# A change to a kernel

A Trainium2 kernel in Tile for eight cores. Each change is traced through the code before it is run; then its result is given, and at the end why.

## The inputs

From the reference program:

~~~python
kernel_name = 'mk_rec_standalone_d1_rec_r8_39ea29'
_drawn_inputs = setup_float32
def setup_float32(seed: int=0):
    np.random.seed(seed)
    _w = jnp.asarray
    def _rec_inputs():
        import jax
        import jax.numpy as jnp
        _rk = jax.random.key(0)
        r_features = jax.random.uniform(jax.random.fold_in(_rk, 1), (512, 2, 5128), jnp.float32, 0.0, 1)
        r_stm = 0.00782532 + 1.00527 * jax.random.normal(jax.random.fold_in(_rk, 2), (512, 2, 1), jnp.float32)
        return (r_features, r_stm)
    r_features, r_stm = _rec_inputs()
    def _L0_rec_setup():
        import jax, jax.numpy as jnp
        import numpy as np
        B, P, NUM_FEATURES, M = (512, 2, 5128, 512)
        key = jax.random.key(0)
        ks = jax.random.split(key, 8)
        return {'features': jax.random.uniform(ks[0], (B, P, NUM_FEATURES), dtype=jnp.float32), 'stm': jax.random.normal(ks[1], (B, P, 1), dtype=jnp.float32), 'W_ft': jax.random.normal(ks[2], (M, NUM_FEATURES), dtype=jnp.float32) * 0.01, 'b_ft': jax.random.normal(ks[3], (M,), dtype=jnp.float32) * 0.01, 'W1': jax.random.normal(ks[4], (32, 2 * M), dtype=jnp.float32) * 0.05, 'b1': jax.random.normal(ks[5], (32,), dtype=jnp.float32) * 0.05, 'W2': jax.random.normal(ks[6], (1, 32), dtype=jnp.float32) * 0.1, 'b2': jax.random.normal(ks[7], (1,), dtype=jnp.float32) * 0.1}
    _L0_rec_all = _L0_rec_setup()
    _L0_rec_in = {k: v for k, v in _L0_rec_all.items() if k in ('W_ft', 'b_ft', 'W1', 'b1', 'W2', 'b2')}
    del _L0_rec_all
    return {'r_features': r_features, 'r_stm': r_stm, 'L0_rec_W_ft': _L0_rec_in['W_ft'], 'L0_rec_b_ft': _L0_rec_in['b_ft'], 'L0_rec_W1': _L0_rec_in['W1'], 'L0_rec_b1': _L0_rec_in['b1'], 'L0_rec_W2': _L0_rec_in['W2'], 'L0_rec_b2': _L0_rec_in['b2']}
def setup_float32(seed=0):
    import zlib
    import numpy as np
    out = dict(_drawn_inputs(seed))
    spreads = {}
    factors = {'L0_rec_b_ft': 2.8}
    for name, (base, spread) in spreads.items():
        noise = np.random.default_rng([zlib.crc32(name.encode()), seed]).standard_normal(out[name].shape)
        drawn = base * np.exp(spread * noise) if base else spread * noise
        out[name] = jnp.asarray(drawn.astype(out[name].dtype))
    for name, factor in factors.items():
        out[name] = (out[name] * factor).astype(out[name].dtype)
    return out
def setup_inputs():
    return {k: jnp.asarray(v).astype(jnp.bfloat16) for k, v in setup_float32(0).items()}
~~~

## The kernel

This version passes the check below.

~~~python
from concourse import bass, mybir
from concourse.libnrt import (
    PhysicalAddress,
    get_dma_mask_from_physical,
    logical_to_physical_core_id,
)
from concourse.masks import make_identity
CHIP = 8
NODE = 128
AX = ("core_a", "core_b", "hbm")
KT = 5
FS = 641
PAIRS = [("A", 6), ("B", 4), ("C", 2)]
STEP = {2 * _j + _s: (_n, _q, _s) for _j, (_n, _q) in enumerate(PAIRS) for _s in range(2)}
STEP |= {6 + _h: ("s", 1, _h) for _h in range(2)}
QW, QO = 256, 96
LEAD = (0, 0, 0, QO)
def input_shard_spec():
    return {
        "L0_rec_W_ft": (None, AX),
        "r_stm": (AX, None, None),
    }
def _mask(src, dst, n):
    free = get_dma_mask_from_physical(src, dst)
    eng = [e for e in range(16) if free >> e & 1][:n]
    return sum(1 << e for e in eng), len(eng)
def kernel(tc, ins, outs):
    nc = tc.nc
    bf = mybir.dt.bfloat16
    f32 = mybir.dt.float32
    A = mybir.AluOpType
    ET = mybir.EngineType
    F = mybir.ActivationFunctionType
    X, W = ins["r_features"], ins["L0_rec_W_ft"]
    Xr = X[:, :, :].rearrange("b p f -> (b p) f")
    out = outs[0]
    with (
        tc.sbuf_pool(name="s", bufs=1) as pool,
        tc.psum_pool(name="ring", bufs=4) as ring,
        tc.psum_pool(name="pone", bufs=1) as pone,
    ):
        wn = [pool.tile([128, FS], bf, name=f"wn{mb}") for mb in range(4)]
        xn = pool.tile([128, 640], bf, name="xn")
        xa = pool.tile([128, 4, QO + QW], bf, name="xa")
        xp = {n: pool.tile([128, j, QO + QW], bf, name=f"xp{n}") for n, j in (("B0", 4), ("B1", 4), ("C", 8))}
        xb = pool.tile([128, 4, QO + QW], bf, name="xb")
        xo = pool.tile([128, 640], bf, name="xo")
        wt = pool.tile([128, KT, 512], bf, name="wt")
        xt = [pool.tile([128, KT, 128], bf, name=f"xt{i}") for i in range(8)]
        part = [pool.tile([128, 512], bf, name=f"part{s}") for s in range(6)]
        part += [pool.tile([128, 256], bf, name=f"part6{h}") for h in range(2)]
        recv = {f"{n}{j}": pool.tile([128, 512], bf, name=f"recv{n}{j}") for n, _ in PAIRS for j in range(2)}
        recv |= {f"s{h}": pool.tile([128, 256], bf, name=f"recvs{h}") for h in range(2)}
        sums = {n: pool.tile([128, 512], bf, name=f"sum{n}") for n in ("A", "B", "AB", "AC", "all")}
        ident = pool.tile([128, 128], bf, name="ident")
        diag = pool.tile([128, 128], bf, name="diag")
        junk = pool.tile([128, 512], bf, name="junk")
        xlt = pool.tile([9, 128], bf, name="xlt")
        stm_b = pool.tile([9, 128], bf, name="stm_b")
        xl9 = pool.tile([128, 128], bf, name="xl9")
        wl9 = pool.tile([128, 512], bf, name="wl9")
        wlr = pool.tile([1, 512], bf, name="wlr")
        stm_c = pool.tile([128, 1], bf, name="stm_c")
        stm_f = pool.tile([128, 1], f32, name="stm_f")
        w1n = pool.tile([128, 8, 32], bf, name="w1n")
        w1t = pool.tile([128, 8, 32], bf, name="w1t")
        b1r = pool.tile([1, 32], bf, name="b1r")
        b2r = pool.tile([64, 1], bf, name="b2r")
        w1s = pool.tile([128, 8, 32], bf, name="w1s")
        w2c = pool.tile([128, 32], bf, name="w2c")
        drop = pool.tile([64, 32], f32, name="drop")
        drops = pool.tile([64, 1], f32, name="drops")
        top = pool.tile([64, 33], f32, name="top")
        rise = [pool.tile([1, 33], bf, name=f"rise{j}") for j in range(2)]
        ones = pool.tile([1, 64], bf, name="ones")
        warm = pool.tile([1, 64], bf, name="warm")
        l1 = [pool.tile([128, 128], bf, name=f"l1{h}") for h in range(4)]
        l2w = pool.tile([64, 33], f32, name="l2w")
        res = pool.tile([64, 1], bf, name="res")
        gat = nc.dram_tensor("gat", [8, 64], bf)
        bank = [pone.tile([128, 512], f32, name=f"bank{h}") for h in range(4)]
        red = [t[:, 0:128] for t in bank]
        with tc.manual_schedule(engines={ET.PE, ET.DVE, ET.Activation, ET.SP, ET.Pool}):
            make_identity(nc, ident[:])
            nc.vector.memset(junk[:], 0.0)
            nc.vector.memset(ones[:], 1.0)
            nc.vector.memset(wl9[:], 0.0)
            def xor(p, s):
                return (p | s) - (p & s)
            def quarters(dst, row, n, qs=range(4), eng=nc.sync, p=None):
                for i in qs:
                    eng.dma_start(
                        out=dst[32 * i : 32 * i + 32, :, QO - LEAD[i] : QO - LEAD[i] + QW],
                        in_=Xr[bass.ds(row(p), n), bass.ds(p * FS + 160 * i - LEAD[i], QW)].rearrange(
                            "(j b) c -> b j c", b=32
                        ),
                    )
            def row(i):
                _, q, s = STEP[i]
                return (lambda p: xor(p, 1) * 128) if i == 6 else (lambda p: (6 - (p & 6) if q == 6 else xor(p & 6, q)) * 128 + 128 * s)
            pidp = nc.gpsimd.partition_id()
            quarters(xa, row(1), 128, [3], nc.gpsimd, pidp)
            quarters(xp["B0"], row(2), 128, range(2, 4), nc.gpsimd, pidp)
            quarters(xp["B1"], row(3), 128, range(2, 4), nc.gpsimd, pidp)
            quarters(xp["C"], row(4), 256, range(2, 4), nc.gpsimd, pidp)
            stm = ins["r_stm"][:, :, :].rearrange("b p o -> (b p o)")
            with tc.collective(
                replica_groups=[list(range(8))],
                shared_outs=[r[:] for r in recv.values()] + [gat[:], wl9[0:8, :]],
                sems=6,
            ) as cc:
                nc.vector.memset(xlt[:], 1.0)
                def load_w(mb, eng):
                    eng.dma_start(out=wn[mb][:], in_=W[128 * mb : 128 * mb + 128, :])
                load_w(0, nc.sync)
                load_w(1, nc.scalar)
                load_w(2, nc.scalar)
                nc.scalar.dma_start(out=stm_c[:], in_=stm.unsqueeze(1))
                pid = nc.sync.partition_id()
                f0 = pid * FS
                nc.sync.dma_start(out=xn[:], in_=Xr[bass.ds(row(0)(pid), 128), bass.ds(f0, 640)])
                nc.vector.memset(xl9[:], 0.0)
                nc.scalar.copy(warm[:], ones[:])
                nc.vector.memset(wn[3][:, 0:512], 0.0)
                load_w(3, nc.scalar)
                quarters(xa, row(1), 128, range(3), p=pid)
                quarters(xp["B0"], row(2), 128, range(2), p=pid)
                quarters(xp["B1"], row(3), 128, range(2), p=pid)
                quarters(xp["C"], row(4), 256, range(2), p=pid)
                quarters(xb, row(6), 128, p=pid)
                nc.sync.dma_start(out=xo[:], in_=Xr[bass.ds(pid * 128, 128), bass.ds(f0, 640)])
                nc.sync.dma_start(out=stm_b[:], in_=stm.unsqueeze(0).to_broadcast([9, 128]))
                nc.sync.dma_start(
                    out=xlt[0:8, :], in_=Xr[bass.ds(pid * 128, 128), 640 : 8 * FS : FS].rearrange("n r -> r n")
                )
                w1v = ins["L0_rec_W1"][:, :].rearrange("n (c i a) -> i n c a", i=4, a=32)
                nc.gpsimd.dma_start(out=wlr[:], in_=W[:, 640:641].rearrange("m o -> o m"))
                nc.gpsimd.dma_start(out=wl9[8:9, :], in_=ins["L0_rec_b_ft"][:].unsqueeze(0))
                for i in range(4):
                    nc.sync.dma_start(out=w1n[32 * i : 32 * i + 32], in_=w1v[i])
                for h in range(2):
                    nc.sync.dma_start(
                        out=w2c[64 * h : 64 * h + 64], in_=ins["L0_rec_W2"][:, :].to_broadcast([64, 32])
                    )
                nc.sync.dma_start(out=b1r[:], in_=ins["L0_rec_b1"][:].unsqueeze(0))
                nc.sync.dma_start(out=b2r[:], in_=ins["L0_rec_b2"][:].unsqueeze(0).to_broadcast([64, 1]))
                idle = ring.tile([128, 512], f32, name="acc")
                for w in (512, 512, 512, 512, 128):
                    nc.tensor.matmul(idle[:, 0:w], lhsT=junk[:, 0:128], rhs=junk[:, 0:w], start=True, stop=True)
                def transposes(src, dst, spec):
                    v = src[:, 0:640].rearrange("p (c k) -> p k c", k=KT)
                    for t, ks, copy in spec:
                        t = t[:].bitcast(bf)[:, 0 : 128 * len(ks)].rearrange("p (k c) -> p k c", c=128)
                        for k in ks:
                            nc.tensor.transpose(t[:, k - ks[0], :], v[:, k], ident[:])
                        copy(dst[:, ks[0] : ks[-1] + 1, :], t)
                def wcols(mb):
                    return wt[:, :, 128 * mb : 128 * mb + 128]
                def dve_xpose(dst, src):
                    v = src[:, :, QO : QO + 160].rearrange("p j (a k) -> p k j a", k=KT)
                    for k in range(KT):
                        nc.vector.transpose(dst[:, k, :], v[:, k])
                def acc():
                    return ring.tile([128, 512], f32, name="acc")
                def mm(a, i, lo=0, hi=512):
                    for k in range(KT):
                        nc.tensor.matmul(a, lhsT=xt[i][:, k, :], rhs=wt[:, k, lo:hi], start=k == 0, stop=k == KT - 1)
                def into_red(src, lo, dg, mb, last=False):
                    nc.tensor.matmul(
                        red[mb], lhsT=src[:, lo : lo + 128], rhs=dg, start=False, stop=last, skip_group_check=True
                    )
                sem = {n: cc.sems[j] for n, j in zip(recv, (0, 0, 1, 1, 2, 3, 4, 3))}
                cnt = {}
                def send(steps):
                    for arm in tc.SwitchCoreId([ET.Pool], n=2 * NODE):
                        par = arm.node_id_4 & 1
                        rank = arm.logical % CHIP
                        base = arm.logical % NODE - rank
                        src = arm.pa.phys % NODE
                        for i in steps:
                            if i == 3:
                                cc.remote_dma_broadcast_einops(
                                    wl9[0:8, :], wlr[:], remote_sem=sem["A0"], repeat="R p f -> S (R p) f"
                                )
                            n, q, s = STEP[i]
                            if n == "s":
                                to, slot = rank ^ 1, f"s{s}"
                            else:
                                to, slot = ((rank & 6) ^ q) + s, f"{n}{rank & 1}"
                            dst = logical_to_physical_core_id(base + to, par, trn_type="TRN2")
                            pa = PhysicalAddress.from_phys(dst)
                            mask, cnt[slot] = _mask(src, dst, 8 if q & 4 else 16)
                            cc.remote_dma(
                                recv[slot][:], part[i][:], remote_sem=sem[slot],
                                pid=pa.pnc, routing_id=pa.rid, dma_engine_mask=mask,
                            )
                def arrived(*names, more=0, also=()):
                    cc.wait_inc(
                        sem[names[0]], more + sum(cnt[n] for n in names), acquire=[recv[n][:] for n in names] + list(also)
                    )
                def add(dst, x, y):
                    nc.vector.tensor_tensor(dst[:], x[:], y[:], op=A.add)
                vcopy, scopy = nc.vector.tensor_copy, nc.scalar.copy
                lo, hi, full = range(0, 2), range(2, 5), range(0, 5)
                transposes(wn[0], wcols(0), [(bank[0], full, vcopy)])
                transposes(wn[1], wcols(1), [(bank[1], full, scopy)])
                transposes(wn[2], wcols(2), [(bank[2], full, vcopy)])
                transposes(xn, xt[0], [(bank[3], lo, scopy), (bank[0], hi, vcopy)])
                transposes(wn[3], wcols(3), [(bank[1], lo, scopy), (bank[2], hi, vcopy)])
                dve_xpose(xt[1], xa[:])
                a = acc()
                for h in range(2):
                    mm(a[:, 256 * h : 256 * h + 256], 0, 256 * h, 256 * h + 256)
                nc.scalar.copy(part[0][:], a[:])
                dve_xpose(xt[2], xp["B0"][:])
                dve_xpose(xt[3], xp["B1"][:])
                for i in range(1, 4):
                    if i == 3:
                        nc.scalar.copy(stm_f[:], stm_c[:])
                        nc.scalar.activation(diag[:], ident[:], F.Copy, scale=stm_f[:, 0:1])
                    a = acc()
                    mm(a[:], i)
                    nc.scalar.copy(part[i][:], a[:])
                for s in range(2):
                    dve_xpose(xt[4 + s], xp["C"][:, 4 * s : 4 * s + 4, :])
                dve_xpose(xt[6], xb[:])
                for i in range(4, 6):
                    a = acc()
                    mm(a[:], i)
                    nc.scalar.copy(part[i][:], a[:])
                v = xo[:].rearrange("p (c k) -> p k c", k=KT)
                for k in range(KT):
                    t = bank[k // 4][:, 128 * (k % 4) : 128 * (k % 4) + 128]
                    nc.tensor.matmul(t, lhsT=v[:, k], rhs=diag[:], start=True, stop=True)
                scopy(xt[7][:, 0:4, :], bank[0][:].rearrange("p (k c) -> p k c", c=128))
                for h in range(2):
                    a = acc()
                    mm(a[:, 0:256], 6, 256 * h, 256 * h + 256)
                    nc.scalar.copy(part[6 + h][:], a[:, 0:256])
                    if h == 0:
                        scopy(xt[7][:, 4, :], bank[1][:, 0:128])
                nc.scalar.activation(rise[1][:, 0:32], w2c[0:1], F.Relu, scale=-1.0)
                nc.scalar.activation(top[:, 0:32], w2c[0:64], F.Abs)
                nc.scalar.activation(drop[:], w2c[0:64], F.Relu, scale=-1.0, accum_out=drops[:])
                nc.scalar.activation(top[:, 32:33], drops[:], F.Identity, bias=b2r[:, 0:1], scale=-1.0)
                send(range(8))
                arrived("A0", "A1", more=16, also=[wl9[0:8, :]])
                arrived("B0", "B1")
                for n in ("C0", "s0"):
                    arrived(n)
                arrived("C1", "s1")
                for t in part[4:]:
                    nc.gpsimd.memset(t[0:1, 0:1], 0.0)
                nc.gpsimd.memset(rise[0][:, 32:33], 3e38)
                nc.gpsimd.memset(rise[1][:, 32:33], 0.0)
                nc.gpsimd.tensor_tensor(rise[0][:, 0:32], b1r[:], w2c[0:1], op=A.mult)
                add(sums["A"], recv["A0"], recv["A1"])
                nc.vector.tensor_tensor(xl9[0:9, :], xlt[:], stm_b[:], op=A.mult)
                add(sums["B"], recv["B0"], recv["B1"])
                add(sums["AB"], sums["A"], sums["B"])
                nc.vector.transpose(w1t[:].rearrange("p c n -> p (c n)"), w1n[:].rearrange("p c n -> p (c n)"))
                cols = [slice(256 * h, 256 * h + 256) for h in range(2)]
                for c in cols:
                    nc.vector.tensor_tensor(sums["AC"][:, c], sums["AB"][:, c], recv["C0"][:, c], op=A.add)
                for h, c in enumerate(cols):
                    nc.vector.tensor_tensor(sums["all"][:, c], sums["AC"][:, c], recv[f"s{h}"][:], op=A.add)
                    if h == 0:
                        nc.vector.tensor_tensor(
                            w1s[:], w1t[:], w2c[:].unsqueeze(1).to_broadcast([128, 8, 32]), op=A.mult
                        )
                ps2 = acc()[0:64, 0:33]
                def own(mb, ks):
                    for k in ks:
                        nc.tensor.matmul(
                            red[mb], lhsT=wt[:, k, 128 * mb : 128 * mb + 128], rhs=xt[7][:, k, :],
                            start=k == 0, stop=False, skip_group_check=True,
                        )
                def received(mb):
                    into_red(recv["C1"], 128 * mb, diag[:], mb)
                    into_red(sums["all"], 128 * mb, diag[:], mb, True)
                    nc.vector.tensor_scalar(l1[mb][:], red[mb], 0.0, 1.0, op0=A.max, op1=A.min)
                def layer1(mb):
                    for p in range(2):
                        nc.tensor.matmul(
                            ps2[:, 0:32], lhsT=l1[mb][:, p::2], rhs=w1s[:, 4 * p + mb, :],
                            start=False, stop=(mb == 3 and p == 1), skip_group_check=True,
                        )
                for mb in range(3):
                    own(mb, full)
                for mb in range(3):
                    into_red(wl9, 128 * mb, xl9[:], mb)
                own(3, range(0, 3))
                for mb in range(3):
                    received(mb)
                own(3, range(3, 5))
                into_red(wl9, 384, xl9[:], 3)
                received(3)
                for j in range(2):
                    nc.tensor.matmul(ps2, lhsT=ones[:], rhs=rise[j][:], start=j == 0, stop=False, skip_group_check=True)
                for mb in range(4):
                    layer1(mb)
                with nc.allow_low_precision("one rounding of a sum in f32"):
                    nc.vector.scalar_tensor_tensor(
                        l2w[:], ps2, 0.0, top[:], op0=A.max, op1=A.min, accum_out=res[:]
                    )
                for arm in tc.SwitchCoreId([ET.Pool], n=2 * NODE):
                    par = arm.node_id_4 & 1
                    rank = arm.logical % CHIP
                    base = arm.logical % NODE - rank
                    dst = logical_to_physical_core_id(base, par, trn_type="TRN2")
                    pa = PhysicalAddress.from_phys(dst)
                    mask, _ = _mask(arm.pa.phys % NODE, dst, 8)
                    cc.remote_dma(
                        gat[rank : rank + 1, :].rearrange("o n -> n o"), res[:], remote_sem=cc.sems[5],
                        pid=pa.pnc, routing_id=pa.rid, dma_engine_mask=mask,
                    )
                for arm in tc.SwitchCoreId([ET.Pool], n=2 * NODE):
                    if arm.logical % CHIP == 0:
                        cc.wait_inc(cc.sems[5], 64, acquire=[gat[:]])
        with tc.If(pid == 0):
            nc.sync.dma_start(out=out[:, :].rearrange("(r n) o -> r (n o)", r=8), in_=gat[:, :])
~~~

## The check

Each version is built for the chip and then run in the instruction-level simulator with its race detector on. The run must end, and the outputs must be finite and agree with the reference within bounds. A version can fail by a data race, a semaphore race, a deadlock, NaN or inf, wrong values, a read of memory that it has not written, or a refusal by the build. The simulator fills memory that was never written with NaN and refuses most reads of bytes that still belong to an earlier tile. Tile gives a tile its slot at its first write; tiles of one tag take their slots in the order in which the code first writes them, while other ready work may be reordered; a deadlock over slots is found when the kernel is built. The race detector takes semaphore waits and drains, with what follows from them, as order. Queue order serves between TensorE's matmuls and transposes, except in the row-tile case below; on another engine it does not order a compute instruction's write after an earlier compute instruction's read, whatever the distance. It also counts as data races, when nothing orders them, two engines on one PSUM bank and 32-partition quadrant, reads included; two matmuls from different row tiles of one tiling mode into one bank and quadrant; and two Pool instructions in which different Q7 cores both read or both write the same 16 partitions, the cores being counted from each operand's start partition. A wait on an engine's compute instruction covers its earlier compute instructions. Most reads of SBUF or PSUM bytes last written under another tensor's name are refused, padding included.

## Change 1, to the kernel above

~~~diff
--- before.py
+++ after.py
@@ -264,10 +264,6 @@
                     nc.vector.tensor_tensor(sums["AC"][:, c], sums["AB"][:, c], recv["C0"][:, c], op=A.add)
                 for h, c in enumerate(cols):
                     nc.vector.tensor_tensor(sums["all"][:, c], sums["AC"][:, c], recv[f"s{h}"][:], op=A.add)
-                    if h == 0:
-                        nc.vector.tensor_tensor(
-                            w1s[:], w1t[:], w2c[:].unsqueeze(1).to_broadcast([128, 8, 32]), op=A.mult
-                        )
                 ps2 = acc()[0:64, 0:33]
                 def own(mb, ks):
                     for k in ks:
@@ -303,6 +299,7 @@
                     nc.vector.scalar_tensor_tensor(
                         l2w[:], ps2, 0.0, top[:], op0=A.max, op1=A.min, accum_out=res[:]
                     )
+                nc.gpsimd.tensor_tensor(w1s[:], w1t[:], w2c[:].unsqueeze(1).to_broadcast([128, 8, 32]), op=A.mult)
                 for arm in tc.SwitchCoreId([ET.Pool], n=2 * NODE):
                     par = arm.node_id_4 & 1
                     rank = arm.logical % CHIP
~~~

### Trace

1. The diff, in order.
 - Hunk 1 removes, from the `for h, c in enumerate(cols)` loop, the `h == 0` VectorE product into `w1s` [128, 8, 32] bf16, from `w1t` and a broadcast of `w2c`.
 - Hunk 2 adds the same product as `nc.gpsimd.tensor_tensor(w1s[:], w1t[:], ...)`, after the `scalar_tensor_tensor` into `l2w`/`res` and before the Pool `SwitchCoreId` that sends `res`.
 - No tag, shape, bank, semaphore or constant changes.

2. Operands of the added line. `w1s` and `w1t` are [128, 8, 32] bf16 SBUF tiles. `w2c[:].unsqueeze(1).to_broadcast([128, 8, 32])` has partition dim 128, a step of 0 over 8, and 32 columns. All three start at partition 0 and none is in PSUM, so the rule of the Trainium skill's GPSIMD page that this engine has no PSUM access is kept. An elementwise product on Pool already exists: `nc.gpsimd.tensor_tensor(rise[0][:, 0:32], b1r[:], w2c[0:1], op=A.mult)`. The operands are legal.

3. Who writes the inputs? `w1t` is written by `nc.vector.transpose(w1t[:]..., w1n[:]...)`, which stands above the `cols` loops. `w2c` is loaded by two SP DMAs, 64 partitions each, covering 0 to 127. Both writes come earlier in the code than the new line, under their own names. As DVE to Pool and DMA to Pool edges they are tracked, and Tile produces the waits.

4. Neighbours on the queues. On DVE, removing the block leaves add(`all`, h=0), then add(`all`, h=1). These write columns 0:256 and 256:512 of `sums["all"]` and read `recv["s0"]` and `recv["s1"]`; neither touches `w1s`. On Pool, the new line sits between the memsets/`rise[0]` product and the `gat` send. Every Pool operand nearby starts at partition 0 with matching core shares, so no cross-core pairing arises. The send itself needs only `res`.

5. Who reads `w1s`? Only `layer1(mb)`: `rhs=w1s[:, 4 * p + mb, :]`, with `lhsT=l1[mb][:, p::2]`. First trip, mb=0: p=0 reads `w1s[:, 0, :]` and p=1 reads `w1s[:, 4, :]`. Middle, mb=2: slices 2 and 6. Last, mb=3: slices 3 and 7. Over four trips, all eight slices on 128 partitions are read. These calls stand in `for mb in range(4): layer1(mb)`, above the `scalar_tensor_tensor`, and so above the new write.

6. Is there another writer of `w1s` before those reads? The name occurs at its `pool.tile` call, in the removed block, in `layer1`, and now in the added line. No memset and no DMA names it. After hunk 1 nothing writes it ahead of `layer1`.

7. Could the Pool instruction still run first, since engines run independently and Pool might be free early? Dependencies are recorded as the instructions are traced. When the `layer1` matmuls are traced, `w1s` has no earlier write, so they get no wait on Pool. When the Pool product is traced afterwards, it sees earlier readers of the same bytes and becomes a write after a read: it must wait for the matmuls. The recorded edge therefore runs from the matmuls to the product, the opposite of what the values need. No reordering may turn it round.

8. What do the matmuls then read? `w1s` is in a `bufs=1` pool under its own name and has no data. Either the read is refused because the tile has not had its first write, or its bytes are the NaN fill of memory never written. On the second path the NaN would flow into `ps2[:, 0:32]`; but the unwritten read comes before any of that.

9. Could it show as a deadlock instead? The slot is given at the first write, and that write waits for the matmul readers; if the builder made readers wait for a slot, that would be a cycle. The printed lines show no such wait for a reader, so this stays a lesser possibility. A data race is not expected either, since the write after the reads is ordered by a tracked edge.

10. Weighing. The operand rules, the inputs and the queue neighbours all close. The one finding is certain on every schedule: all eight `layer1` matmuls consume `w1s` before its only write. The forecast is that the version fails by a read of memory never written, met at `layer1(0)` with `w1s[:, 0, :]`; NaN in `ps2` would be only its consequence.

Verdict before the run: it reads memory that it has not written, or goes out of bounds (chance of passing: 2 in 100).

### Result

The version read memory that it had not written, or went out of bounds.

~~~text
concourse.bass_interp.WorkerFailure: Worker process crashed during simulation: 1 (exit code 1), 2 (exit code 1), 3 (exit code 1), 4 (exit code 1), 5 (exit code 1), 6 (exit code 1), 7 (exit code 1), 8 (exit code 1)
Worker 1 raised RuntimeError: Attempt to read data for sbuf tensor w1s_158 (id: 61) accessed memory that's uninitialized
(The other workers' errors are in this exception's `raised`, and on stderr.)
~~~

## Trying a fix

Steps 5, 6 and 8 found this fault. The message's `w1s_158` (id 61) is the tile `w1s`; worker 1 raised it, and eight workers crashed. The product must precede `layer1` in code; after the `w1t` transpose, before `ps2 = acc()[0:64, 0:33]`, it stays on Pool.

~~~diff
--- before.py
+++ after.py
@@ -265,4 +265,5 @@
                 for h, c in enumerate(cols):
                     nc.vector.tensor_tensor(sums["all"][:, c], sums["AC"][:, c], recv[f"s{h}"][:], op=A.add)
+                nc.gpsimd.tensor_tensor(w1s[:], w1t[:], w2c[:].unsqueeze(1).to_broadcast([128, 8, 32]), op=A.mult)
                 ps2 = acc()[0:64, 0:33]
                 def own(mb, ks):
@@ -300,5 +301,4 @@
                         l2w[:], ps2, 0.0, top[:], op0=A.max, op1=A.min, accum_out=res[:]
                     )
-                nc.gpsimd.tensor_tensor(w1s[:], w1t[:], w2c[:].unsqueeze(1).to_broadcast([128, 8, 32]), op=A.mult)
                 for arm in tc.SwitchCoreId([ET.Pool], n=2 * NODE):
                     par = arm.node_id_4 & 1
~~~

The product now has its tracked inputs before it and all eight `layer1` reads after it, so the matmuls wait for Pool. The Pool queue gains a wait on the DVE transpose, itself behind the A and B sums; this core's sends of parts 0 to 7 already precede it, so no cycle forms. All three operands start at partition 0, so the Q7 cores match. The version should pass. Chance of passing: 94 in 100.

The patched version passed the check.

The run confirms that the eight `layer1` matmuls find `w1s` written, and that the product is legal on Pool with these operands; the patched version was not run on a chip. The patch cures the fault: the matmuls take a tracked wait on the product. It keeps the move off VectorE and gives up only the late place below the `scalar_tensor_tensor`. The printed code shows no other place to mend.

## Why change 1 failed

Tile takes dependencies from the order in which the code issues accesses: a read is ordered only after writes issued above it, and a write issued below becomes a write after that read. The message and the patched run, in which only the place of the product differs, agree with this rule. Before the change, the VectorE product in the `h == 0` branch stood ahead of `layer1` and protected these reads.

A chip would be harmed too: by the code, `layer1` would multiply by whatever bytes SBUF held, and `ps2` and `res` would be wrong (not run).

The trace in hindsight. The forecast was right, and by the real cause. Steps 5 to 7 decided it, and they hold. The result settles the doubt of step 8 between a refused read and NaN carried onward: the read was refused. It also settles step 9, since the program was built and simulated, so no deadlock came at the build. The legality found in step 2 is borne out by the patched version, which runs the same Pool operands and passes the check.

To carry over. When a producer is moved to another engine and another place in a Tile kernel, check that its new line still precedes every reader in code order; an idle engine does not make a later-issued write serve an earlier-issued read.
